# Causal latent attention and a mixture-of-experts layer, eight batches

A Trainium2 kernel in raw Bass, and a series of changes to it. Each change is traced through the code, then its result is given.

`work_order` lays out pieces of work in ticks. Each engine program walks the same list with `walk()`, handling a piece at a lag that `LAG` or the branch itself gives. For a pair of heads `i`, the tensor engine writes causal scores into PSUM banks. The vector engine takes negated row maxima into `nmax`, and the scalar engine writes exponentials to `pp` and row sums to `rs`; transposes, the product with the values and the output projection follow, and routed and shared experts add their part. The engines are not ordered against each other by default: each step waits on counting semaphores such as `p_S`, `v_max` and `a_exp`, through `Waits`, which drops a wait for a value no higher than one already awaited, and `released` guards the reuse of a bank.

## The inputs

The reference program's inputs, by name, type and shape:

~~~text
L0_attn_x: float32 [8, 512, 256]
L0_attn_w_kv_down: float32 [256, 128]
L0_attn_w_kv_up: float32 [128, 2048]
L0_attn_w_q: float32 [256, 1024]
L0_attn_w_out: float32 [1024, 256]
L0_ffn_gate_w: float32 [8, 256]
L0_ffn_lb_bias: float32 [8]
L0_ffn_expert_gate_w: float32 [8, 128, 256]
L0_ffn_expert_up_w: float32 [8, 128, 256]
L0_ffn_expert_down_w: float32 [8, 256, 128]
L0_ffn_shared_gate_w: float32 [256, 256]
L0_ffn_shared_up_w: float32 [256, 256]
L0_ffn_shared_down_w: float32 [256, 256]
~~~

## The kernel

This version passes the check below. Parts that the changes do not touch are left out, as marked.

~~~python
from contextlib import ExitStack
import concourse.bass as bass
from concourse import mybir
F32 = mybir.dt.float32
F32R = mybir.dt.float32r
BF16 = mybir.dt.bfloat16
U32 = mybir.dt.uint32
ALU = mybir.AluOpType
ACT = mybir.ActivationFunctionType
AX = mybir.AxisListType
NBATCH = 8
T = 512
C = 256
NH = 16
NE = 8
NW = NE + 2
EPS = 1e-5
MB = 512
NBLK = 23
TOKENS = NBATCH * T
NHT = NBATCH * NH
PT_AT = [0, 512, 1152, 1024]
PT_Z = 896
PT_W = 1408
P_AT = [0, 128, 384, 768]
SPLIT_ORDER = [NE, NE + 1] + list(range(NE))
ROUTE_SUMS = 23
ROUTE_GAP = 12
ROUTE_OPS = 60
LAG = {"exp": 2, "pt": 3, "ya": 2, "y": 5, "yh": 7, "yl": 8, "q": 2, "k": 1, "v": 3, "sg": 2, "h": 1, "hh": 3, "hl":
       8, "bt": 2, "rr": 3, "rb": 11, "max": 0, "pth": 0, "yb": 1}
AT = {"query": (0.3, 1.3), "key": (2.0, 2.6), "value": (1.7, 3.6), "out_part": (4.0, 1.3), "stats": -3.7, "scale":
      -2.9, "rows": -1.3, "first": 53.0, "last": 177.0, "split": 0.9, "shared0": 19.0}
HELD = {"scores": 3, "transposes": 4, "attend": 4, "query": 3, "key": 3, "value": 4, "gate_up": 3, "out_part": 2,
        "down": 2, "recip_rows": 1, "block_rows": 5}
TAKERS = ("norm_rows", "gate_logits", "gate_columns", "latent", "query", "key", "value", "out_part", "gate_up", "down",
          "block_rows", "tokens_columns")
class Waits:
    def __init__(self, engine):
        self.engine = engine
        self.made = {}
    def wait_ge(self, sem, value):
        if value > self.made.get(id(sem), 0):
            self.made[id(sem)] = value
            self.engine.wait_ge(sem, value)
def work_order():
    ticks = [[]]
    fill, items, groups = {}, [], []
    def put(*piece):
        ticks[-1].append(piece)
    def tick(n=1):
        for _ in range(n):
            ticks.append([])
    def at(u, *piece):
        fill.setdefault(int(u // 1), []).append((u % 1, piece))
    for P in range(NHT // 2):
        at(4 * (P - 2) + AT["query"][P % 2] if P else -9, "query", P)
        at(4 * (P - 2) + AT["key"][P % 2] if P else -8, "key", P)
    for Gr in range(NHT // 4):
        at(4 * (2 * Gr - 2) + AT["value"][0], "value", Gr, 0)
        at(4 * (2 * Gr - 1) + AT["value"][1], "value", Gr, 1)
        at(4 * (2 * Gr + 2) + AT["out_part"][0], "out_part", Gr, 0)
        at(4 * (2 * Gr + 3) + AT["out_part"][1], "out_part", Gr, 1)
    for b in range(NBATCH):
        u = 32 * b
# ... lines 66 to 71 left out
    for b in range(1, NBATCH):
        at(2 * b + AT["stats"], "norm_stats", b)
        at(2 * b + AT["scale"], "norm_scale", b)
        at(2 * b + AT["rows"], "norm_rows", b, 0)
        at(2 * b + AT["rows"] + 0.05, "norm_rows", b, 1)
    for b in range(NBATCH):
        at(2 * b + 0.7, "gate_logits", b)
# ... lines 79 to 81 left out
    for i in range(NW):
        at(2 * i + AT["split"], "split_moe", i)
    at(18, "routing")
    for i in range(3):
# ... lines 86 to 130 left out
    def place(u, end):
        for _, piece in sorted(fill.pop(u, []), key=lambda x: x[0]):
            if piece[0] == "ring_load" and piece[1] >= len(items):
                continue
            put(*piece)
            if piece[0] in TAKERS:
                tick()
            if end:
                tick(4)
        if u < 0:
            tick(3)
# ... lines 142 to 182 left out
def attention_moe_kernel(nc, x, w_q, w_kvd, w_kvu, w_out, gate_w, lb_bias, w_moe, consts, out):
    ctx = ExitStack()
    with ctx:
        def sb(name, shape, dt=F32):
            return ctx.enter_context(nc.sbuf_tensor(name, shape, dt))
        def new_sem(name):
            return ctx.enter_context(nc.semaphore("s_" + name))
# ... lines 190 to 199 left out
        wr = sb("wr", [128, 3, 2, 768], F32R)
        xs = sb("xs", [128, 2, 2, 512], F32R)
        xg = sb("xg", [128, 2, 2, 512], F32R)
        lat = sb("lat", [128, 2, 512], F32R)
        vv = sb("vv", [128, 2, 4, 4, 128], F32R)
        qk = sb("qk", [128, 2, 2, 2, 512], F32R)
        pp = sb("pp", [128, 4, 1280])
        ptH = sb("ptH", [128, PT_W], F32R)
        ptL = sb("ptL", [128, PT_W], F32R)
        rb = sb("rb", [128, 512])
        yf = sb("yf", [128, 512])
        yy = sb("yy", [128, 2, 2, 512], F32R)
        acc = sb("acc", [128, 3, 4, 256])
        xr = sb("xr", [128, 4, 256])
        hf = sb("hf", [128, 2, 512])
        hh = sb("hh", [128, 3, 2, 512], F32R)
        ident = sb("ident", [128, 128])
        identb = sb("identb", [128, 2, 128], BF16)
        maskb = sb("maskb", [128, 2, 128], BF16)
        gw = sb("gw", [128, 2, 8])
        gwH = sb("gwH", [128, 2, 8], F32R)
        gwL = sb("gwL", [128, 2, 8], F32R)
        lb = sb("lb", [128, 8])
        ones = sb("ones", [128, 128])
        st = sb("st", [128, 4, 6])
        mv = sb("mv", [128, 4, 2])
        ve = sb("ve", [128, 4])
        half = sb("half", [128, 4])
        rstd = sb("rstd", [128, 4])
        nmax = sb("nmax", [128, 4, 4])
        rs = sb("rs", [128, 4, 8])
        rr = sb("rr", [128, 4, 8])
        rrT = sb("rrT", [8, 2, 128])
        lg = sb("lg", [128, 32, 8])
        kc = sb("kc", [128, 136])
        m1 = sb("m1", [128, 32])
        m2 = sb("m2", [128, 32])
# ... lines 237 to 239 left out
        PS = [ctx.enter_context(nc.psum_tensor(f"PS{i}", [128, 512], F32)) for i in range(8)]
        xs_d = nc.dram_tensor("xs_scratch", [NBATCH, 128, 2048], F32)
        wm_d = nc.dram_tensor("wm_scratch", [NW * 128, 1536], F32)
        xn_d = nc.dram_tensor("xn_scratch", [TOKENS, C], F32)
        id_d = nc.dram_tensor("id_scratch", [NBLK * MB, 1], F32)
        y_d = nc.dram_tensor("y_scratch", [NBLK * MB, C], F32)
        rr_d = nc.dram_tensor("rr_scratch", [4, 2, 4, 128], F32)
        part_d = nc.dram_tensor("part_scratch", [TOKENS, C], F32)
# ... lines 248 to 265 left out
        p_xt, p_lgt, p_lgc, p_tot, p_idt, p_lat, p_q, p_k, p_v = (
            new_sem("p_" + n) for n in ("xt", "lgt", "lgc", "tot", "idt", "lat", "q", "k", "v"))
        p_S, p_T, p_rb, p_PV, p_out, p_bt, p_gu, p_dn = (
            new_sem("p_" + n) for n in ("S", "T", "rb", "PV", "out", "bt", "gu", "dn"))
        a_whi, a_xth, a_lgr, a_sig, a_lat, a_q, a_k, a_v, a_exp, a_pt, a_rb, a_yb, a_yh, a_wo = (
# ... lines 271 to 282 left out
        def walk():
            for i in range(len(ticks)):
                for lag in range(12, -1, -1):
                    if i >= lag:
                        for piece in ticks[i - lag]:
                            yield (lag, piece[0]) + tuple(piece[1:]) + (0,) * (3 - len(piece))
# ... lines 289 to 303 left out
        def last_add(b):
            return max(fixed[b, 0], fixed[b, 1])
        def split_done(i):
            q = SPLIT_ORDER.index(i)
            return d_wmd[q % 2], 16 * (q // 2 + 1)
        def down_done(k):
            return 2 * group_of[k] + 2
# ... lines 311 to 347 left out
        def bank(*piece):
            return bank_of[piece]
        def released(*piece):
            before = before_of[piece]
            if not before:
                return g_cst, 1
            return released_by[before[0]](*before[1:])
# ... lines 355 to 372 left out
        ROUTE = ["s", "w", "c0", "c1", "A", "tot", "pos", "tri"]
        yr = xg[:, :, :, :].rearrange("p a c n -> p (a c n)").bitcast(F32)
        def rv(name, n=256):
            i = 1024 + 256 * ROUTE.index(name)
            return acc_flat[:, i:i + n]
        def rv3(name):
            return rv(name).rearrange("p (t e) -> p t e", e=8)
        def wr_flat(i):
            return wr_all[:, 2048 * i:2048 * i + 2048]
        def x_in(b):
            return acc[:, 1 + b % 2, :, :]
        def xT_part(b, c):
            if b < 1:
                return xs[:, 0, c, :], xs[:, 1, c, :]
            w = wr_flat(b % 2)
            return w[:, c * 512:c * 512 + 512], w[:, 1024 + c * 512:1536 + c * 512]
        def xs_ready(b):
            return (v_xtl, 2) if b < 1 else (d_xs, 16 * b)
        def scaled(b):
            return (g_xn, 4 * b) if b else (v_xn, 4)
        def out_w(c):
            s = slice(c * 1024, c * 1024 + 1024)
            return (w_out[:, s],) + tuple(a[:, :, :].rearrange("p c n -> p (c n)")[:, s] for a in (woH, woL))
        def rows128(d):
            return d.rearrange("(t p) c -> p t c", p=128)
        def tile2(g):
            return g[:, :].rearrange("p (t n) -> p t n", t=2)
        def S_tiles(j):
            return (0, 1) if j == 0 else (j + 1,)
        def exps(n, t):
            P, h = divmod(n, 2)
            return 8 * P + (1 + 2 * h, 2 + 2 * h, 5 + h, 7 + h)[t]
        def f32(a):
            return a.bitcast(F32)
        def sync_program(e):
            w = Waits(e)
            e.dma_start(x_in(0), rows128(x[0])).then_inc(d_xin[0], 16)
            e.dma_start(ident[:, :], consts[:, 0:128]).then_inc(d_ident, 16)
            e.dma_start(hf[:, 0, 0:384], consts[:, 0:384]).then_inc(d_mask, 16)
            e.dma_start(hf[0:64, 1, 0:384], consts[64:128, 0:384]).then_inc(d_mask, 16)
            e.dma_start(hf[64:128, 1, 0:384], consts[0:64, 0:384]).then_inc(d_mask, 16)
            e.dma_start(gw[:, :, :], gate_w).then_inc(d_gw, 16)
            e.dma_start(lb[:, :], lb_bias).then_inc(d_lb, 16)
# ... lines 416 to 424 left out
            def moe_load(q):
                if q:
                    w.wait_ge(g_wm, q)
                else:
                    w.wait_ge(v_wlo, whi_at["v"])
                e.dma_start(xr_w, w_moe[SPLIT_ORDER[q]]).then_inc(d_wmraw, 16)
            for lag, kind, i, j in walk():
# ... lines 432 to 488 left out
                elif kind == "ring_load" and lag == 0 and items[i][0] == "s":
# ... lines 490 to 497 left out
                    e.dma_start(f32(wr_all[:, 1536 * (i % 3):1536 * (i % 3) + 1536]),
                                wm_d[r:r + 128, :]).then_inc(d_ring_s[i % 3], 16)
                elif kind == "down" and lag == 1 and items[groups[i][0]][0] == "r":
                    b = items[groups[i][0]][1]
                    r = MB * b + 256 * j
# ... lines 503 to 526 left out
                    e.dma_start(acc[:, 0, :, :].rearrange("p t n -> p (t n)"), out_w(i)[0]).then_inc(d_wout, 16)
            w.wait_ge(d_fstore, 16 * 5)
            w.wait_ge(d_store[0], 16 * 4)
            w.wait_ge(d_store[1], 16 * 4)
        def tensor_program(e):
            w = Waits(e)
            def three(o, pairs, first=True, last=True):
                for i, (aH, aL, bH, bL) in enumerate(pairs):
                    e.matmul(o, aH, bH, start=first and i == 0, stop=False)
                    e.matmul(o, aH, bL, start=False, stop=False)
                    done = e.matmul(o, aL, bH, start=False, stop=last and i == len(pairs) - 1)
                return done
            for lag, kind, i, j in walk():
                if lag:
                    continue
                if kind in released_by and kind not in ("totals", "scores"):
                    g = bank(kind, i, j)
                    free = released(kind, i, j)
                if kind == "scores" and j == 1:
                    pass
                elif kind == "scores":
                    w.wait_ge(v_q, i + 1)
                    w.wait_ge(v_k, i + 1)
                    w.wait_ge(v_cst, 4)
                    kH, qH = qk[:, i % 2, 0, 0, :], qk[:, i % 2, 0, 1, :]
                    kL, qL = qk[:, i % 2, 1, 0, :], qk[:, i % 2, 1, 1, :]
                    runs = (((0, 0, 256, 0),), ((1, 256, 256, 0), (2, 0, 384, 1))) if j == 0 else (((3, 0, 512, 2),),)
                    for run in runs:
                        for t, at, n, jj in run:
                            q = slice(128 * t, 128 * t + 128)
                            for h in range(2):
                                w.wait_ge(*released(kind, i, 2 * jj + h))
                            for a, m, first in ((qH, kH, True), (qH, kL, False), (qL, kH, False)):
                                for h in range(2):
                                    r = slice(64 * h, 64 * h + 64)
                                    e.matmul(bank(kind, i, 2 * jj + h)[:, at:at + n], a[r, q], m[r, 0:n], start=first,
                                             stop=False)
                        for t, at, n, jj in run:
                            m0 = at + 128 * t
                            for first in (True, False):
                                for h in range(2):
                                    r = slice(64 * h, 64 * h + 64)
                                    c = 0 if first else 64
                                    u = h if first else 1 - h
                                    done = e.matmul(bank(kind, i, 2 * jj + h)[:, m0 + c:m0 + 128], identb[r, u, :],
                                                    maskb[r, u, c:128], start=False, stop=not first)
                                    if t and not first:
                                        done.then_inc(p_S, 1)
                elif kind == "transposes":
                    w.wait_ge(*free)
                    for kt, q0, at in ([(j, j, 0)] if j < 2 else [(3, 3, 0), (2, 2, 128)]):
                        for t in range(q0, 4):
                            w.wait_ge(a_exp, exps(i, t))
                            o = g[:, at + 128 * (t - q0):at + 128 * (t - q0) + 128]
                            done = e.transpose(o, pp[:, i % 4, P_AT[t] + 128 * kt:P_AT[t] + 128 * kt + 128], ident[:, :])
                    done.then_inc(p_T, 1)
                elif kind == "attend":
                    Gr = i // 4
                    w.wait_ge(v_v, 2 * Gr + 2)
                    w.wait_ge(v_pt, 3 * i + 1)
                    w.wait_ge(*free)
                    for kt in range(4):
                        w.wait_ge(v_pt, 3 * i + min(kt, 2) + 1)
                        q0, at, n = ((0, 0, 512), (128, 512, 384), (256, 1152, 256), (256, 896, 256))[kt]
                        for m in (ptH, ptL):
                            done = e.matmul(g[:, q0:q0 + n], vv[:, Gr % 2, kt, i % 4, :], m[:, at:at + n],
                                            start=kt == 0 and m is ptH, stop=kt == 3 and m is ptL)
                    done.then_inc(p_PV, 1)
                elif kind == "recip_rows":
                    w.wait_ge(v_rr, i + 1)
                    w.wait_ge(*free)
                    e.transpose(g[0:8, 0:128], rr[:, i % 4, :], ident[:, :]).then_inc(p_rb, 1)
                elif kind == "query":
                    b, p = divmod(i, 8)
                    s = slice(p * 128, p * 128 + 128)
                    w.wait_ge(*xs_ready(b))
                    w.wait_ge(v_wlo, whi_at["q1"])
                    w.wait_ge(*free)
                    three(g[:, :], [(wqH[:, c, s], wqL[:, c, s], xs[:, 0, c, :], xs[:, 1, c, :])
                                    for c in range(2)]).then_inc(p_q, 1)
                elif kind == "key":
                    b, p = divmod(i, 8)
                    s = slice(p * 128, p * 128 + 128)
                    w.wait_ge(v_lat, b + 1)
                    w.wait_ge(v_wlo, whi_at["k"])
                    w.wait_ge(*free)
                    three(g[:, :], [(wkH[:, s], wkL[:, s], lat[:, 0, :], lat[:, 1, :])]).then_inc(p_k, 1)
                elif kind == "value":
                    b, g4 = divmod(i, 4)
                    s = slice(g4 * 256, g4 * 256 + 256)
                    w.wait_ge(v_lat, b + 1)
                    w.wait_ge(v_wlo, whi_at["v"])
                    w.wait_ge(*free)
                    for n in range(2):
                        t = slice((2 * j + n) * 128, (2 * j + n) * 128 + 128)
                        done = three(g[:, n * 256:n * 256 + 256], [(lat[:, 0, t], lat[:, 1, t], wvH[:, s], wvL[:, s])])
                    done.then_inc(p_v, 1)
                elif kind == "latent":
                    w.wait_ge(*xs_ready(i))
# ... lines 626 to 629 left out
                elif kind == "out_part":
# ... lines 631 to 634 left out
                    for n in range(2):
                        t = slice((2 * j + n) * 128, (2 * j + n) * 128 + 128)
                        done = three(g[:, 256 * n:256 * n + 256],
                                     [(yy[:, p, 0, t], yy[:, p, 1, t], woH[:, 2 * g4 + p, :], woL[:, 2 * g4 + p, :])
                                      for p in range(2)])
                    done.then_inc(p_out, 1)
                elif kind == "norm_rows":
                    w.wait_ge(*scaled(i))
                    w.wait_ge(d_ident, 16)
                    w.wait_ge(*free)
                    for t in range(4):
                        done = e.transpose(g[:, t * 128:t * 128 + 128], x_in(i)[:, t, j * 128:j * 128 + 128], ident[:, :])
                    done.then_inc(p_xt, 1)
                elif kind == "gate_logits":
                    w.wait_ge(v_xtl, 2 * i + 2)
                    w.wait_ge(v_cst, 2)
                    w.wait_ge(*free)
                    three(g[0:8, :], [(gwH[:, c, :], gwL[:, c, :]) + xT_part(i, c) for c in range(2)]).then_inc(p_lgt, 1)
                elif kind == "gate_columns":
                    w.wait_ge(a_lgr, i + 1)
                    w.wait_ge(*free)
                    for t in range(4):
                        done = e.transpose(g[:, 8 * t:8 * t + 8], hf[0:8, 1, 128 * t:128 * t + 128], ident[0:8, 0:8])
                    done.then_inc(p_lgc, 1)
                elif kind == "totals":
                    g, g2 = bank("totals", 0, 0), bank("totals", 1, 0)
                    w.wait_ge(v_ro, ROUTE_SUMS)
                    w.wait_ge(g_cst, 1)
                    w.wait_ge(d_tri, 16)
                    w.wait_ge(*released("totals", 0, 0))
                    w.wait_ge(*released("totals", 1, 0))
                    e.matmul(g[:, 0:256], ones[:, :], rv("A"), start=True, stop=True)
                    e.matmul(g[:, 256:512], rv("tri", 128), rv("A"), start=True, stop=True).then_inc(p_tot, 1)
                    e.matmul(g2[:, 0:8], ones[:, :], e1[:, :], start=True, stop=True).then_inc(p_tot, 1)
                elif kind == "tokens_columns":
                    w.wait_ge(d_idl, 16)
# ... lines 671 to 673 left out
                elif kind == "block_rows":
                    w.wait_ge(d_xr, 64 * i + 64)
                    w.wait_ge(*free)
                    for t in range(4):
                        done = e.transpose(g[:, t * 128:t * 128 + 128], xr[:, t, j * 128:j * 128 + 128], ident[:, :])
                    done.then_inc(p_bt, 1)
                elif kind == "gate_up":
                    item = items[i]
# ... lines 682 to 693 left out
                elif kind == "down":
# ... lines 695 to 697 left out
                    for n in range(2):
                        t = slice((2 * j + n) * 128, (2 * j + n) * 128 + 128)
                        done = three(g[:, 256 * n:256 * n + 256],
                                     [(hh[:, k % 3, 0, t], hh[:, k % 3, 1, t], wr[:, k % 3, 0, 512:768],
                                       wr[:, k % 3, 1, 512:768]) for k in range(k0, k0 + n_items)])
                    done.then_inc(p_dn, 1)
        def scalar_program(e):
            w = Waits(e)
            def copy(o, i):
                return e.activation(o, i, ACT.Copy)
            for lag, kind, i, j in walk():
# ... lines 709 to 727 left out
                elif kind == "gate_logits" and lag == 0:
                    w.wait_ge(p_lgt, i + 1)
                    if i:
                        w.wait_ge(p_lgc, i)
                    copy(hf[0:8, 1, :], bank(kind, i, j)[0:8, :]).then_inc(a_lgr, 1)
                elif kind == "routing" and lag == 0:
                    w.wait_ge(v_lg, NBATCH)
                    w.wait_ge(p_xt, 2 * NBATCH)
                    for b in (NBATCH - 2, NBATCH - 1):
                        w.wait_ge(d_xn[b % 2], 16 * (b // 2 + 1))
                    e.activation(rv("s"), lgf, ACT.Exp, scale=-1.0).then_inc(a_sig, 1)
                elif kind == "latent" and lag == 0:
                    w.wait_ge(p_lat, i + 1)
# ... lines 741 to 743 left out
                    copy(lat[:, 0, :], bank(kind, i, j)[:, :]).then_inc(a_lat, 1)
                elif kind == "query" and lag == 0:
                    w.wait_ge(p_q, i + 1)
                    if i >= 2:
                        w.wait_ge(p_S, 6 * (i - 1))
                    copy(qk[:, i % 2, 0, 1, :], bank(kind, i, j)[:, :]).then_inc(a_q, 1)
                elif kind == "key" and lag == 0:
                    w.wait_ge(p_k, i + 1)
                    if i >= 2:
                        w.wait_ge(p_S, 6 * (i - 1))
                    e.activation(qk[:, i % 2, 0, 0, :], bank(kind, i, j)[:, :], ACT.Copy, scale=0.125).then_inc(a_k, 1)
                elif kind == "value" and lag == 0:
                    w.wait_ge(p_v, 2 * i + j + 1)
                    if i >= 2:
                        w.wait_ge(p_PV, 4 * (i - 2) + 4)
                    copy(vv[:, i % 2, 2 * j:2 * j + 2, :, 0:64],
                         bank(kind, i, j)[:, :].rearrange("p (t h n) -> p t h n", t=2, h=4)).then_inc(a_v, 1)
                elif kind == "scores" and lag == LAG["exp"]:
                    for h in range(2):
                        g = bank(kind, i, 2 * j + h)
                        for t in S_tiles(j):
                            n = 128 * (t + 1)
                            at = 256 if t == 1 else 0
                            b = 2 * (i % 2) + h
                            w.wait_ge(v_max, exps(2 * i + h, max(t, 1)))
                            if i >= 2:
                                w.wait_ge(p_T, 3 * (2 * (i - 2) + h) + min(t, 2) + 1)
                            else:
                                w.wait_ge(v_wlo, whi_at["q1"])
                            if i >= 4:
                                w.wait_ge(v_rr, i - 3)
                            e.activation(pp[:, b, P_AT[t]:P_AT[t] + n], g[:, at:at + n], ACT.Exp,
                                         bias=nmax[:, b, t:t + 1],
                                         accum_out=rs[:, i % 4, 2 * t + h:2 * t + h + 1]).then_inc(a_exp, 1)
                elif kind == "transposes" and lag == LAG["pth"]:
                    at, n = ((0, 512), (512, 384), (1024, 384))[j]
                    w.wait_ge(p_T, 3 * i + j + 1)
                    if i:
                        w.wait_ge(p_PV, i)
                    else:
                        w.wait_ge(g_cst, 4)
                    copy(ptH[:, at:at + n], bank(kind, i, j)[:, 0:n]).then_inc(a_pt, 1)
                elif kind == "recip_rows" and lag == 0:
                    w.wait_ge(p_rb, i + 1)
                    if i >= 2:
                        w.wait_ge(d_rr, 16 * i - 16)
                    copy(rrT[:, i % 2, :], bank(kind, i, j)[0:8, 0:128]).then_inc(a_rb, 1)
                elif kind == "attend" and lag == LAG["yb"]:
                    P, h = divmod(i, 2)
                    w.wait_ge(p_PV, i + 1)
# ... lines 794 to 796 left out
                elif kind == "attend" and lag == LAG["yh"] and i % 2:
                    P = i // 2
# ... lines 799 to 801 left out
                    copy(yy[:, P % 2, 0, :], yf[:, :]).then_inc(a_yh, 1)
                elif kind == "block_rows" and lag == 0:
                    w.wait_ge(p_bt, 2 * i + j + 1)
                    if i:
                        w.wait_ge(p_gu, 2 * routed_item[i - 1] + 2)
                    copy(xg[:, 0, j, :], bank(kind, i, j)[:, :]).then_inc(a_bt, 1)
                elif kind == "gate_up" and lag == 0 and j == 0:
                    w.wait_ge(p_gu, 2 * i + 1)
                    if i >= 2:
                        w.wait_ge(g_hl, i - 1)
                    else:
                        w.wait_ge(p_lgc, NBATCH)
                    e.activation(hf[:, i % 2, :], bank(kind, i, j)[:, :], ACT.Tanh, scale=0.5).then_inc(a_tanh, 1)
                elif kind == "gate_up" and lag == LAG["hh"] and j == 1:
                    w.wait_ge(v_h, i + 1)
                    if i >= 3:
                        w.wait_ge(p_dn, down_done(i - 3))
                    else:
                        w.wait_ge(d_wmd[0], 16 * (NW // 2))
                        w.wait_ge(d_wmd[1], 16 * (NW // 2))
                    copy(hh[:, i % 3, 0, :], hf[:, i % 2, :]).then_inc(a_hh, 1)
                elif kind == "down" and lag == 0 and items[groups[i][0]][0] == "r":
                    b = items[groups[i][0]][1]
# ... lines 825 to 830 left out
        def route_ops(e, w):
            count = [0]
            def own():
                if count[0]:
                    w.wait_ge(v_ro, count[0])
                count[0] += 1
            def tt(o, a, b, op):
                own()
                e.tensor_tensor(o, a, b, op).then_inc(v_ro, 1)
            def ts(o, a, s1, s2, op1, op2=None):
                own()
                if op2 is None:
                    e.tensor_scalar(o, a, s1, None, op1).then_inc(v_ro, 1)
                else:
                    e.tensor_scalar(o, a, s1, s2, op1, op2).then_inc(v_ro, 1)
            def reduce(o, a, op):
                own()
                e.tensor_reduce(o, a, AX.X, op).then_inc(v_ro, 1)
            def recip(o):
                own()
                e.reciprocal(o, o).then_inc(v_ro, 1)
            def cp(o, a):
                own()
                e.tensor_copy(o, a).then_inc(v_ro, 1)
            def bm(m):
                return m[:, :].unsqueeze(2).to_broadcast([128, 32, 8])
            def bt(m):
                return m.unsqueeze(1).to_broadcast([128, 32, 8])
            w.wait_ge(d_kc, 16)
# ... lines 860 to 937 left out
            yield
            tt(rv3("pos"), rv3("pos"), bt(before), ALU.add)
            yield
            for k, m in enumerate((m1, m2)):
# ... lines 942 to 946 left out
                yield
                tt(rv3("A"), rv3(f"c{k}"), bt(wm[:, :]), ALU.mult)
                yield
                reduce(coef[:, 32 * k:32 * k + 32], rv3("A"), ALU.add)
# ... lines 951 to 958 left out
            yield
            own()
            e.tensor_scalar(be, be, pcol, None, ALU.add).then_inc(v_ro, 1)
            yield
            cp(row_of, be)
            assert count[0] == ROUTE_OPS, count[0]
            yield
        def vector_program(e):
            w = Waits(e)
            route = route_ops(e, w)
            def low(o, a, hi):
                return e.tensor_tensor(o, a, f32(hi), ALU.subtract)
            w.wait_ge(d_gw, 16)
            e.tensor_copy(gwH[:, :, :], gw[:, :, :]).then_inc(v_cst, 1)
            w.wait_ge(v_cst, 1)
            low(gwL[:, :, :], gw[:, :, :], gwH[:, :, :]).then_inc(v_cst, 1)
            w.wait_ge(d_mask, 48)
            e.tensor_copy(identb[:, :, :], hf[:, :, 0:128]).then_inc(v_cst, 1)
            e.tensor_copy(maskb[:, :, :], hf[:, :, 128:256]).then_inc(v_cst, 1)
            for lag, kind, i, j in walk():
                if kind == "norm_stats" and lag == 0:
                    a = x_in(i)
                    w.wait_ge(d_xin[i % 2], 16 * (i // 2 + 1))
                    if i:
                        w.wait_ge(v_mv, 4 * i)
                    for t in range(4):
                        e.bn_stats(st[:, t, :], a[:, t, :]).then_inc(v_st, 1)
                    if i:
                        w.wait_ge(*scaled(i - 1))
                        w.wait_ge(g_ve, i)
                    for t in range(4):
                        w.wait_ge(v_st, 4 * i + t + 1)
                        e.bn_aggr(mv[:, t, :], st[:, t, :]).then_inc(v_mv, 1)
                elif kind == "norm_scale" and lag == 0 and i == 0:
                    a = x_in(i)
                    w.wait_ge(g_rstd, i + 1)
                    for t in range(4):
# ... lines 996 to 1026 left out
                elif kind == "latent" and lag == 1:
                    w.wait_ge(a_lat, i + 1)
                    low(lat[:, 1, :], bank(kind, i, j)[:, :], lat[:, 0, :]).then_inc(v_lat, 1)
                elif kind == "query" and lag == LAG["q"]:
                    w.wait_ge(a_q, i + 1)
                    low(qk[:, i % 2, 1, 1, :], bank(kind, i, j)[:, :], qk[:, i % 2, 0, 1, :]).then_inc(v_q, 1)
                elif kind == "key" and lag == LAG["k"]:
                    w.wait_ge(a_k, i + 1)
                    e.scalar_tensor_tensor(qk[:, i % 2, 1, 0, :], bank(kind, i, j)[:, :], 0.125, f32(qk[:, i % 2, 0, 0, :]),
                                           ALU.mult, ALU.subtract).then_inc(v_k, 1)
                elif kind == "value" and lag == LAG["v"]:
                    w.wait_ge(a_v, 2 * i + j + 1)
                    low(vv[:, i % 2, 2 * j:2 * j + 2, :, 64:128],
                        bank(kind, i, j)[:, :].rearrange("p (t h n) -> p t h n", t=2, h=4),
                        vv[:, i % 2, 2 * j:2 * j + 2, :, 0:64]).then_inc(v_v, 1)
                elif kind == "scores" and lag == LAG["max"]:
                    for h in range(2):
                        g = bank(kind, i, 2 * j + h)
                        b = 2 * (i % 2) + h
                        if i >= 2:
                            w.wait_ge(a_exp, exps(2 * (i - 2) + h, S_tiles(j)[-1]))
                        w.wait_ge(p_S, 6 * i + 2 * j + h + 1)
                        for t in S_tiles(j):
                            at = 256 if t == 1 else 0
                            e.tensor_reduce(nmax[:, b, t:t + 1], g[:, at:at + 128 * (t + 1)], AX.X, ALU.max,
                                            negate=True).then_inc(v_max, 1)
                elif kind == "transposes" and lag == LAG["pt"]:
                    at, n = ((0, 512), (512, 384), (1024, 384))[j]
                    w.wait_ge(a_pt, 3 * i + j + 1)
                    low(ptL[:, at:at + n], bank(kind, i, j)[:, 0:n], ptH[:, at:at + n]).then_inc(v_pt, 1)
                elif kind == "recip" and lag == 0:
                    w.wait_ge(a_exp, 8 * i + 8)
                    if i >= 4:
                        w.wait_ge(p_rb, i - 3)
                    e.reciprocal(rr[:, i % 4, :], rs[:, i % 4, :]).then_inc(v_rr, 1)
                elif kind == "attend" and lag == LAG["ya"]:
                    s = slice(64 * (i % 2), 64 * (i % 2) + 64)
                    w.wait_ge(a_yb, i + 1)
                    e.tensor_tensor(yf[s, :], bank(kind, i, j)[0:64, :], yf[s, :], ALU.add).then_inc(v_ya, 1)
                elif kind == "out_part" and lag == 0:
                    b = i // 4
                    a = acc[:, b % 2, 2 * j:2 * j + 2, :]
                    w.wait_ge(p_out, 2 * i + j + 1)
                    w.wait_ge(d_acc[b % 2], 16 * (b // 2 + 1))
                    w.wait_ge(v_add, added[kind, i, j] - 1)
                    e.tensor_tensor(a, a, tile2(bank(kind, i, j)), ALU.add).then_inc(v_add, 1)
                elif kind == "down" and lag == 0 and items[groups[i][0]][0] == "s":
                    b = items[groups[i][0]][1]
                    a = acc[:, b % 2, 2 * j:2 * j + 2, :]
# ... lines 1076 to 1078 left out
                    e.tensor_tensor(a, a, tile2(bank(kind, i, j)), ALU.add).then_inc(v_add, 1)
                elif kind == "block_rows" and lag == LAG["bt"]:
                    w.wait_ge(a_bt, 2 * i + j + 1)
                    low(xg[:, 1, j, :], bank(kind, i, j)[:, :], xg[:, 0, j, :]).then_inc(v_bt, 1)
                elif kind == "gate_up" and lag == LAG["sg"] and j == 0:
                    t = hf[:, i % 2, :]
                    w.wait_ge(a_tanh, i + 1)
                    e.scalar_tensor_tensor(t, t, 1.0, bank(kind, i, j)[:, :], ALU.add, ALU.mult).then_inc(v_sg, 1)
                elif kind == "gate_up" and lag == LAG["h"] and j == 1:
                    t = hf[:, i % 2, :]
                    w.wait_ge(p_gu, 2 * i + 2)
                    w.wait_ge(v_sg, i + 1)
# ... lines 1091 to 1109 left out
        def gpsimd_program(e):
# ... lines 1111 to 1115 left out
            for lag, kind, i, j in walk():
# ... lines 1117 to 1189 left out
                elif kind == "attend" and lag == LAG["y"] and i % 2:
                    P = i // 2
                    w.wait_ge(v_ya, i + 1)
                    w.wait_ge(d_rb, 32 * P + 32)
                    e.tensor_tensor(yf[:, :], yf[:, :], rb[:, :], ALU.mult).then_inc(g_y, 1)
                elif kind == "attend" and lag == LAG["yl"] and i % 2:
                    P = i // 2
# ... lines 1197 to 1201 left out
        def _(eng):
            sync_program(eng)
        @block.scalar
        def _(eng):
            scalar_program(eng)
        @block.vector
        def _(eng):
            vector_program(eng)
        @block.gpsimd
        def _(eng):
            gpsimd_program(eng)
        @block.tensor
        def _(eng):
            tensor_program(eng)
def kernel(**inputs):
# ... lines 1217 to 1220 left out
    def rows(w, n):
        return np.ascontiguousarray(w.reshape(n, 128, -1).transpose(1, 0, 2).reshape(128, -1))
# ... lines 1223 to 1239 left out
    arrays = {
# ... lines 1241 to 1246 left out
        "lb_bias": np.tile(a["L0_ffn_lb_bias"][None, :], (128, 1)),
# ... lines 1248 to 1252 left out
    args = [nc.dram_tensor(k, v.shape, mybir.dt.from_np(v.dtype), kind="ExternalInput").ap() for k, v in arrays.items()]
    args.append(nc.dram_tensor("out_0", (NBATCH, T, C), F32, kind="ExternalOutput").ap())
# ... lines 1255 to 1258 left out
~~~

## The check

Each version is built for the chip and then run in the instruction-level simulator with its race detector on. The run must end, and the outputs must be finite and agree with the reference within bounds. A version can fail by a data race (a PSUM bank conflict among them), a semaphore race, a deadlock, NaN or inf, wrong values, a read of memory that it has not written, or a refusal by the build. The simulator fills memory that was never written with NaN and refuses most reads of bytes that still belong to an earlier tile.

## Change 1, to the kernel above

This one passes the check and is taken as given; later changes start from it.

~~~diff
--- before.py
+++ after.py
@@ -27,12 +27,12 @@
 ROUTE_SUMS = 23
 ROUTE_GAP = 12
 ROUTE_OPS = 60
-LAG = {"exp": 2, "pt": 3, "ya": 2, "y": 5, "yh": 7, "yl": 8, "q": 2, "k": 1, "v": 3, "sg": 2, "h": 1, "hh": 3, "hl":
-       8, "bt": 2, "rr": 3, "rb": 11, "max": 0, "pth": 0, "yb": 1}
-AT = {"query": (0.3, 1.3), "key": (2.0, 2.6), "value": (1.7, 3.6), "out_part": (4.0, 1.3), "stats": -3.7, "scale":
+LAG = {"exp": 2, "pt": 3, "ya": 2, "y": 5, "yh": 7, "yl": 8, "q": 2, "k": 1, "v": 3, "sg": 2, "h": 0, "hh": 4, "hl":
+       8, "bt": 2, "rr": 3, "rb": 9, "max": 0, "pth": 0, "yb": 1}
+AT = {"query": (0.3, 1.3), "key": (2.3, 2.6), "value": (1.7, 3.0), "out_part": (4.0, 1.3), "stats": -3.7, "scale":
       -2.9, "rows": -1.3, "first": 53.0, "last": 177.0, "split": 0.9, "shared0": 19.0}
-HELD = {"scores": 3, "transposes": 4, "attend": 4, "query": 3, "key": 3, "value": 4, "gate_up": 3, "out_part": 2,
-        "down": 2, "recip_rows": 1, "block_rows": 5}
+HELD = {"scores": 3, "transposes": 4, "attend": 4, "query": 3, "key": 4, "value": 3, "gate_up": 4, "out_part": 1,
+        "down": 2, "recip_rows": 1, "block_rows": 4}
 TAKERS = ("norm_rows", "gate_logits", "gate_columns", "latent", "query", "key", "value", "out_part", "gate_up", "down",
           "block_rows", "tokens_columns")
 class Waits:
@@ -761,6 +761,7 @@
                 elif kind == "scores" and lag == LAG["exp"]:
                     for h in range(2):
                         g = bank(kind, i, 2 * j + h)
+                        w.wait_ge(v_max, 6 * i + 2 * j + h + 1)
                         for t in S_tiles(j):
                             n = 128 * (t + 1)
                             at = 256 if t == 1 else 0
~~~

## Change 2, on top of change 1

~~~diff
--- before.py
+++ after.py
@@ -761,7 +761,6 @@
                 elif kind == "scores" and lag == LAG["exp"]:
                     for h in range(2):
                         g = bank(kind, i, 2 * j + h)
-                        w.wait_ge(v_max, 6 * i + 2 * j + h + 1)
                         for t in S_tiles(j):
                             n = 128 * (t + 1)
                             at = 256 if t == 1 else 0
@@ -1047,9 +1046,11 @@
                         if i >= 2:
                             w.wait_ge(a_exp, exps(2 * (i - 2) + h, S_tiles(j)[-1]))
                         w.wait_ge(p_S, 6 * i + 2 * j + h + 1)
-                        for t in S_tiles(j):
-                            at = 256 if t == 1 else 0
-                            e.tensor_reduce(nmax[:, b, t:t + 1], g[:, at:at + 128 * (t + 1)], AX.X, ALU.max,
+                        if j == 0:
+                            e.tensor_reduce(nmax[:, b, 0:2], g[:, :].rearrange("p (t k) -> p t k", t=2), AX.X, ALU.max,
+                                            negate=True).then_inc(v_max, 1)
+                        else:
+                            e.tensor_reduce(nmax[:, b, j + 1:j + 2], g[:, 0:128 * (j + 2)], AX.X, ALU.max,
                                             negate=True).then_inc(v_max, 1)
                 elif kind == "transposes" and lag == LAG["pt"]:
                     at, n = ((0, 512), (512, 384), (1024, 384))[j]
~~~

The change removes one of the two `v_max` waits before the exponentials and computes both row maxima of the first `scores` bank in one `tensor_reduce`. Two things are to be checked: whether the values from `exps` awaited on `v_max` match the increments `vector_program` makes, and whether all 256 columns now reduced into each of `nmax[:, b, 0:2]` are fit for a row maximum.

`vector_program` now makes two `v_max` increments per `j`, six per pair, so the maximum of (`i`, `j`, `h`) is increment 6i + 2j + h + 1. `scalar_program` still awaits `exps(2 * i + h, max(t, 1))`: 8i plus 2, 4, 5, 6, 7, 8. In pair 0, `t` = 2 with `h` = 0 asks for 5, while `j` = 0 and 1 give 4; the fifth is the `j` = 2 maximum. Later `a_q` increments stand behind that wait, so a `w.wait_ge(a_q, i + 1)` for one of them, ahead of that maximum, closes a circle.

No work order that takes the pairs in turn escapes, since the demand gains two per pair. Pair 5, `h` = 1, `t` = 0 asks for `exps(11, 1)` = 44 with `a_exp` at 42. Increment 44 is pair 7, `j` = 0, `h` = 1, and `vector_program` first waits there for `a_exp` at `exps(11, 1)` = 44. Each engine waits for the other.

The `t` = 0 run writes 256 columns and masks only the first 128, so its maximum may be too large. The exponentials read 128 columns, and a common shift cancels against `rs`. The counts on `v_max` stop the kernel.

Verdict: it deadlocks.

Result: the version deadlocked.

~~~text
DeadlockException: Deadlock detected!
simulate(): machine quiescent with 20 timeline(s) still parked — deadlock:
  core 0 I-4219: parked on SemWait { wait: SyncWait { sync_type: semaphore, id: 165, ant_name: Some("s_a_q"), wait_mode: sem_ge_imm, wait_value: Some(2), wait_reg: None }, receive_overhead_ns: 7 }
  core 0 I-4221: parked on DeviceAcquire { device: Engine { engine: DVE, component: WAIT_STAGE }, role: OTHER, parts: DeviceParts { mask: 65535, mode: 0 } }
  core 0 I-4223: parked on DeviceAcquire { device: Engine { engine: DVE, component: WAIT_STAGE }, role: OTHER, parts: DeviceParts { mask: 65535, mode: 0 } }
  core 0 I-4225: parked on DeviceAcquire { device: Engine { engine: DVE, component: WAIT_STAGE }, role: OTHER, parts: DeviceParts { mask: 65535, mode: 0 } }
[cut]
~~~

## Change 3, on top of change 1

~~~diff
--- before.py
+++ after.py
@@ -215,7 +215,7 @@
         hh = sb("hh", [128, 3, 2, 512], F32R)
         ident = sb("ident", [128, 128])
         identb = sb("identb", [128, 2, 128], BF16)
-        maskb = sb("maskb", [128, 2, 128], BF16)
+        maskb = sb("maskb", [128, 2, 256], BF16)
         gw = sb("gw", [128, 2, 8])
         gwH = sb("gwH", [128, 2, 8], F32R)
         gwL = sb("gwL", [128, 2, 8], F32R)
@@ -542,36 +542,31 @@
                 if kind in released_by and kind not in ("totals", "scores"):
                     g = bank(kind, i, j)
                     free = released(kind, i, j)
-                if kind == "scores" and j == 1:
-                    pass
-                elif kind == "scores":
+                if kind == "scores":
                     w.wait_ge(v_q, i + 1)
                     w.wait_ge(v_k, i + 1)
                     w.wait_ge(v_cst, 4)
+                    banks = [bank(kind, i, 2 * j + h) for h in range(2)]
+                    for h in range(2):
+                        w.wait_ge(*released(kind, i, 2 * j + h))
                     kH, qH = qk[:, i % 2, 0, 0, :], qk[:, i % 2, 0, 1, :]
                     kL, qL = qk[:, i % 2, 1, 0, :], qk[:, i % 2, 1, 1, :]
-                    runs = (((0, 0, 256, 0),), ((1, 256, 256, 0), (2, 0, 384, 1))) if j == 0 else (((3, 0, 512, 2),),)
-                    for run in runs:
-                        for t, at, n, jj in run:
-                            q = slice(128 * t, 128 * t + 128)
+                    for t in S_tiles(j):
+                        n = max(256, 128 * (t + 1))
+                        at = 256 if t == 1 else 0
+                        q = slice(128 * t, 128 * t + 128)
+                        for a, m, first in ((qH, kH, True), (qH, kL, False), (qL, kH, False)):
                             for h in range(2):
-                                w.wait_ge(*released(kind, i, 2 * jj + h))
-                            for a, m, first in ((qH, kH, True), (qH, kL, False), (qL, kH, False)):
-                                for h in range(2):
-                                    r = slice(64 * h, 64 * h + 64)
-                                    e.matmul(bank(kind, i, 2 * jj + h)[:, at:at + n], a[r, q], m[r, 0:n], start=first,
-                                             stop=False)
-                        for t, at, n, jj in run:
-                            m0 = at + 128 * t
-                            for first in (True, False):
-                                for h in range(2):
-                                    r = slice(64 * h, 64 * h + 64)
-                                    c = 0 if first else 64
-                                    u = h if first else 1 - h
-                                    done = e.matmul(bank(kind, i, 2 * jj + h)[:, m0 + c:m0 + 128], identb[r, u, :],
-                                                    maskb[r, u, c:128], start=False, stop=not first)
-                                    if t and not first:
-                                        done.then_inc(p_S, 1)
+                                r = slice(64 * h, 64 * h + 64)
+                                e.matmul(banks[h][:, at:at + n], a[r, q], m[r, 0:n], start=first, stop=False)
+                        m0, mn = (at, 256) if t == 0 else (at + 128 * t, 128)
+                        for u in range(2):
+                            for h in range(2):
+                                r = slice(64 * h, 64 * h + 64)
+                                done = e.matmul(banks[h][:, m0:m0 + mn], identb[r, u, :], maskb[r, u, 0:mn], start=False,
+                                                stop=u == 1)
+                                if u == 1 and t == S_tiles(j)[-1]:
+                                    done.then_inc(p_S, 1)
                 elif kind == "transposes":
                     w.wait_ge(*free)
                     for kt, q0, at in ([(j, j, 0)] if j < 2 else [(3, 3, 0), (2, 2, 128)]):
@@ -766,7 +761,6 @@
                             n = 128 * (t + 1)
                             at = 256 if t == 1 else 0
                             b = 2 * (i % 2) + h
-                            w.wait_ge(v_max, exps(2 * i + h, max(t, 1)))
                             if i >= 2:
                                 w.wait_ge(p_T, 3 * (2 * (i - 2) + h) + min(t, 2) + 1)
                             else:
@@ -975,7 +969,7 @@
             low(gwL[:, :, :], gw[:, :, :], gwH[:, :, :]).then_inc(v_cst, 1)
             w.wait_ge(d_mask, 48)
             e.tensor_copy(identb[:, :, :], hf[:, :, 0:128]).then_inc(v_cst, 1)
-            e.tensor_copy(maskb[:, :, :], hf[:, :, 128:256]).then_inc(v_cst, 1)
+            e.tensor_copy(maskb[:, :, :], hf[:, :, 128:384]).then_inc(v_cst, 1)
             for lag, kind, i, j in walk():
                 if kind == "norm_stats" and lag == 0:
                     a = x_in(i)
@@ -1047,9 +1041,11 @@
                         if i >= 2:
                             w.wait_ge(a_exp, exps(2 * (i - 2) + h, S_tiles(j)[-1]))
                         w.wait_ge(p_S, 6 * i + 2 * j + h + 1)
-                        for t in S_tiles(j):
-                            at = 256 if t == 1 else 0
-                            e.tensor_reduce(nmax[:, b, t:t + 1], g[:, at:at + 128 * (t + 1)], AX.X, ALU.max,
+                        if j == 0:
+                            e.tensor_reduce(nmax[:, b, 0:2], g[:, :].rearrange("p (t k) -> p t k", t=2), AX.X, ALU.max,
+                                            negate=True).then_inc(v_max, 1)
+                        else:
+                            e.tensor_reduce(nmax[:, b, j + 1:j + 2], g[:, 0:128 * (j + 2)], AX.X, ALU.max,
                                             negate=True).then_inc(v_max, 1)
                 elif kind == "transposes" and lag == LAG["pt"]:
                     at, n = ((0, 512), (512, 384), (1024, 384))[j]
~~~

The change issues score matmuls separately for each `j`, widens `maskb` to 256 columns, merges two maxima into one `tensor_reduce`, and drops the `exps`-based `v_max` wait. Two things are to be checked: whether `6 * i + 2 * j + h + 1` on `v_max` covers every `nmax` column the exponentials read, and whether the `identb` and `maskb` matmuls mask every column that the maxima must exclude.

One `tensor_reduce` now runs per (`i`, `j`, `h`): it writes `nmax[:, b, 0:2]` for `j == 0` and column `j + 1` otherwise. Six increments per pair make it number 6i + 2j + h + 1, exactly what `scalar_program` awaits before `for t in S_tiles(j)`, whose tiles are those columns. The awaited values rise by one, so `Waits` issues each. The reduction waits for the same number on `p_S`, which rises twice per `j`, after the last tile's `u == 1` matmul. The Trainium skill's TensorE page states that matmuls complete in program order, so the bank is full.

For either head, `u` = 0 and 1 take complementary 64-row halves of `identb` and `maskb`, so all 128 query rows are covered. The mask matmuls span columns 0-255 for `t` = 0, 384-511 for 1, 256-383 for 2 and 384-511 for 3, up to the end of each reduced range. Columns 128-255 of tile 0 enter only the shift, as its exponentials read 128 columns. Tile 1's `start` clears written-bits, not tile 0's finished data, by the skill's PSUM page.

Verdict: it passes the check.

Result: the version passed the check.

## Change 4, on top of change 1

~~~diff
--- before.py
+++ after.py
@@ -761,7 +761,6 @@
                 elif kind == "scores" and lag == LAG["exp"]:
                     for h in range(2):
                         g = bank(kind, i, 2 * j + h)
-                        w.wait_ge(v_max, 6 * i + 2 * j + h + 1)
                         for t in S_tiles(j):
                             n = 128 * (t + 1)
                             at = 256 if t == 1 else 0
~~~

The change removes the `v_max` wait for `6 * i + 2 * j + h + 1` that stood before the loop over `S_tiles(j)` in the exponential step. Two things are to be checked: whether the remaining wait on `exps(2 * i + h, max(t, 1))` orders each read of `nmax` after its write, and whether it also orders each read of the `scores` bank after the matmuls that fill it.

`vector_program` increments `v_max` once per tile and head, eight times per pair. The maxima are numbers 8i + 1 and 8i + 2 for `h` = 0 at `j` = 0, 8i + 3 and 8i + 4 for `h` = 1, then 8i + 5 + h and 8i + 7 + h. The remaining wait asks for 8i + 2, 8i + 4, 8i + 5 + h and 8i + 7 + h, the last reduction of the bank in question, so `nmax[:, b, t:t + 1]` is written. The removed value, 6i + 2j + h + 1, is smaller in every case. `Waits` issued it only once, as 1 for pair 0, directly in front of the wait for 2.

The bank's reductions wait for `p_S` at 6i + 2j + h + 1. `tensor_program` makes that increment on the closing mask matmul of `t` = 1, 2 or 3 for each head. Tile 0 has none of its own, but it precedes tile 1, and the Trainium skill's TensorE page has matmuls completing in program order. `max(t, 1)` makes tile 0's exponential wait for both reductions, so the vector engine has left the bank before the scalar engine reads it.

Verdict: it passes the check.

Result: the version passed the check.
